# A change to a kernel

A Trainium2 kernel in raw Bass. Each change is traced through the code before it is run; then its result is given, and at the end why.

## The inputs

From the reference program:

~~~python
kernel_name = 'mk_dlrm_tower_d1_rec_r8_6dd591'
~~~

The reference program's inputs, by name, type and shape:

~~~text
dense_ctx: float32 [2048, 16]
ids: int32 [2048, 39]
tbl_0: float32 [1000, 16]
tbl_1: float32 [1000, 16]
tbl_2: float32 [1250, 16]
tbl_3: float32 [125000, 16]
tbl_4: float32 [1250, 16]
tbl_5: float32 [1000, 16]
tbl_6: float32 [1250, 16]
tbl_7: float32 [1000, 16]
tbl_8: float32 [12500, 16]
tbl_9: float32 [1000, 16]
tbl_10: float32 [1000, 16]
tbl_11: float32 [1250, 16]
tbl_12: float32 [12500, 16]
tbl_13: float32 [1250, 16]
tbl_14: float32 [1000, 16]
tbl_15: float32 [12500, 16]
tbl_16: float32 [125000, 16]
tbl_17: float32 [125000, 16]
tbl_18: float32 [12500, 16]
tbl_19: float32 [12500, 16]
tbl_20: float32 [125000, 16]
tbl_21: float32 [125000, 16]
tbl_22: float32 [1000, 16]
tbl_23: float32 [12500, 16]
tbl_24: float32 [12500, 16]
tbl_25: float32 [125000, 16]
tbl_26: float32 [125000, 16]
tbl_27: float32 [12500, 16]
tbl_28: float32 [125000, 16]
tbl_29: float32 [1250, 16]
tbl_30: float32 [12500, 16]
tbl_31: float32 [12500, 16]
tbl_32: float32 [1000, 16]
tbl_33: float32 [1000, 16]
tbl_34: float32 [125000, 16]
tbl_35: float32 [12500, 16]
tbl_36: float32 [125000, 16]
tbl_37: float32 [1250, 16]
tbl_38: float32 [125000, 16]
W_top1: float32 [208, 512]
b_top1: float32 [512]
W_top2: float32 [512, 256]
b_top2: float32 [256]
W_top3: float32 [256, 1]
L0_rec_W0: float32 [1521, 128]
L0_rec_W1: float32 [2496, 128]
~~~

## The kernel

This version passes the check below. Parts that the changes do not touch are left out, as marked.

~~~python
import concourse.bass as bass
from concourse import mybir
from contextlib import ExitStack
P = 128
B = 2048
F = 39
D = 16
L = 128
H = L // 2
TILES = B // P
HALVES = 2
UNITS = TILES * HALVES
DH = D // HALVES
C = DH * P
BANK = 512
SH = 3
ROWS0 = SH * F
PRODUCTS0 = ((0, 0), (1, 0), (0, 1), (1, 1), (0, 2), (1, 2))
STEPS0 = len(PRODUCTS0) + 1
TURNED = (0, 17)
EXTRA = (63, 72)
HALF_A = ((11, 49), (29, 15))
HALF_B = ((29, 10), (1, 39), (8, 15))
HROWS = P // 2
WRAP = 6
RING = SH * 59 + 1
FQ = 9
STEPS1 = 2 + 2 * FQ
LAYS = 1 + FQ
STEPS = STEPS0 + STEPS1
# ... lines 31 to 35 left out
AFTER = (0, 2, 4, 6, 8, 10, 12)
NZ = 4
NS = 3
NX = 6
M1, M2 = 512, 256
K1, K2 = M1 // P, M2 // P
CH = B // BANK
CHUNKS = (0, 2, 1, 3)
DENSE = 16
QUAD = P // 4
FP = mybir.dt.float32
FR = mybir.dt.float32r
U32 = mybir.dt.uint32
ALU = mybir.AluOpType
ACT = mybir.ActivationFunctionType
def turn_before(u):
    return 13 if u == 0 else 3
def lay_parts(n):
    return sum(2 if k % LAYS == 0 else 4 for k in range(n % NX, n + 1, NX))
def at0(u, s):
    return s if u == 0 else STEPS0 + STEPS * (u - 1) + AFTER[s] + 1 + s
def at1(u, s):
    return STEPS0 + STEPS * u + s + (sum(a < s for a in AFTER) if u < UNITS - 1 else 0)
WHOLE_AT = sorted([at0(u, s) for u in range(UNITS) for s in WHOLE0] + [at1(u, s) for u in range(UNITS) for s in WHOLE1])
SPLIT_AT = sorted([at0(u, s) for u in range(UNITS) for s in SPLIT0] + [at1(u, s) for u in range(UNITS) for s in SPLIT1])
WHOLE_NO = {place: n for n, place in enumerate(WHOLE_AT)}
SPLIT_NO = {place: n for n, place in enumerate(SPLIT_AT)}
def tower(nc, ids, tables, ident_in, dense_t, w0_a, w0_b, w1_whole, w1_split, top, top_small, y):
    ctx = ExitStack()
    with ctx:
        def sb(name, shape, dt=FP):
            return ctx.enter_context(nc.sbuf_tensor(name, shape, dt))
        loop = ExitStack()
        def sb_loop(name, shape):
            return loop.enter_context(nc.sbuf_tensor(name, shape, FP))
        def sem(name):
            return ctx.enter_context(nc.semaphore(name))
        x_rows = nc.dram_tensor("x_rows", [UNITS, RING, C], FP, kind="Internal").ap()
        ident = sb("ident", [P, P])
        ids_all = sb("ids_all", [P, TILES, F], U32)
        bases = sb("bases", [P, 2 * C])
        x_ring = sb("x_ring", [P, C])
        x_lay = sb("x_lay", [P, NX * C])
        x_last = sb("x_last", [P, BANK])
        h_pair = sb("h_pair", [P, C])
        h_half = sb("h_half", [P, BANK])
        z_hi = [sb(f"z_hi{n}", [P, C], FR) for n in range(NS)]
        z_lo = [sb(f"z_lo{n}", [P, C], FR) for n in range(NS)]
        r0 = sb("r0", [P, 2 * C])
        r1 = sb("r1", [P, 2 * C])
        w0 = sb("w0", [P, STEPS0, L])
        w0_hi = sb("w0_hi", [P, len(SPLIT0), L], FR)
# ... lines 88 to 97 left out
        emb = [sb_loop(f"emb{n}", [P, (F + WRAP) * D]) for n in range(2)]
        emb_spread = sb_loop("emb_spread", [P, DH, SH * (P // SH + 1)])
        h_quad = [[sb_loop(f"h_quad{n}_{k}", [P, C]) for k in range(2)] for n in range(2)]
# ... lines 101 to 106 left out
        for n in range(2):
            feat_hi.append(sb(f"feat_hi{n}", [P, C], FR))
            feat_lo.append(sb(f"feat_lo{n}", [P, C], FR))
        hid1_hi = [sb(f"hid1_hi{n}", [P, 2 * C], FR) for n in range(2)]
        hid1_lo = [sb(f"hid1_lo{n}", [P, 2 * C], FR) for n in range(2)]
        def half(t, u):
            return t[:, (u % 2) * C:(u % 2 + 1) * C]
        base = [bases[:, c * C:(c + 1) * C] for c in range(2)]
        more = [x_ring[:, :], x_more[:, 0:C], x_more[:, C:2 * C]]
        def lay(u, m):
            n = (LAYS * u + m) % NX
            return x_lay[:, n * C:(n + 1) * C]
        w0_raw_a = r0[:, 0:STEPS0 * L].rearrange("p (s l) -> p s l", s=STEPS0)
        w0_raw_b = r0[:, C:C + STEPS0 * L].rearrange("p (s l) -> p s l", s=STEPS0)
        w1_raw = r1[:, 0:len(SPLIT1) * L].rearrange("p (s l) -> p s l", s=len(SPLIT1))
        w_top = [bases[:, :], x_ring[:, 0:M1]]
        wt1c = [t[:, 0:M1] for t in (w_top_hi, w_top_lo)]
        wt1d = [[t[:, a:a + M1] for t in (w_top_hi, w_top_lo)] for a in (M1, 2 * C)]
        wt2 = [t[:, 2 * M1:2 * C] for t in (w_top_hi, w_top_lo)]
# ... lines 126 to 131 left out
        psA = ctx.enter_context(nc.psum_tensor("psA", [P, 2 * C], FP))
        psB = ctx.enter_context(nc.psum_tensor("psB", [P, 2 * C], FP))
# ... lines 134 to 138 left out
        w0_hi_made = sem("w0_hi_made")
        w0_lo_made = sem("w0_lo_made")
        w1_loaded = sem("w1_loaded")
        w1_raw_loaded = sem("w1_raw_loaded")
        w1_hi_made = sem("w1_hi_made")
        w1_lo_made = sem("w1_lo_made")
        small_loaded = sem("small_loaded")
        top_loaded = sem("top_loaded")
        gathered = [sem(f"gathered{n}") for n in range(2)]
        wrapped = sem("wrapped")
        spread = sem("spread")
        x_turned = sem("x_turned")
        x_kept = sem("x_kept")
        x_stored = sem("x_stored")
        base_loaded = [sem(f"base{n}_loaded") for n in range(2)]
        more_loaded = [sem(f"more{n}_loaded") for n in range(1, 3)]
        half_a_loaded = sem("half_a_loaded")
        half_b_loaded = sem("half_b_loaded")
        lay_loaded = [sem(f"lay_loaded{n}") for n in range(NX)]
# ... lines 158 to 174 left out
        hid1_hi_made = sem("hid1_hi_made")
        hid1_lo_made = sem("hid1_lo_made")
        top1_done = sem("top1_done")
        top1_kept = sem("top1_kept")
        top2_done = sem("top2_done")
        top2_kept = sem("top2_kept")
        top3_done = sem("top3_done")
        y_kept = sem("y_kept")
        y_stored = sem("y_stored")
        block = ctx.enter_context(nc.Block())
        @block.sync
        def _(sp):
            def load_base(u, c):
                if u >= 1:
                    sp.wait_ge(z_made, at0(u - 1, 4 + c) + 1)
                first = SH * TURNED[c]
                src = x_rows[u, first:first + ROWS0:SH, :].unsqueeze(1).to_broadcast([F, SH, C])
                sp.dma_start(base[c][0:ROWS0, :], src).then_inc(base_loaded[c], 16)
                sp.dma_start(base[c][ROWS0:P, :], x_rows[u, EXTRA[c]:EXTRA[c] + P - ROWS0, :]).then_inc(base_loaded[c], 16)
            def load_more(u, t):
                if u >= 1:
                    sp.wait_ge(z_made, at0(u - 1, 2 * t + 1) + 1)
                sp.dma_start(more[t], x_rows[u, 3 * SH * t:3 * SH * t + P, :]).then_inc(more_loaded[t - 1], 16)
            def load_halves(u):
                if u >= 1:
                    sp.wait_ge(z_made, at0(u - 1, STEPS0 - 1) + 1)
                for dst, loaded, runs in ((half_a, half_a_loaded, HALF_A), (half_b, half_b_loaded, HALF_B)):
                    p = 0
                    for f, rows in runs:
                        src = x_rows[u, SH * f:SH * (f + rows - 1) + 1:SH, :]
                        for n in range(2):
                            sp.dma_start(dst[n * HROWS + p:n * HROWS + p + rows, :],
                                         src[:, n * BANK:(n + 1) * BANK]).then_inc(loaded, 16)
                        p += rows
            def load_lay(u, m):
                n = LAYS * u + m
                if n >= NX:
                    pu, pm = divmod(n - NX, LAYS)
                    sp.wait_ge(z_made, at1(pu, 2 * pm + 1 if pm else 0) + 1)
                reps = H if m == 0 else QUAD
                for a in range(P // reps):
                    row = SH * (4 * FQ + a) if m == 0 else SH * (4 * (m - 1) + a)
                    src = x_rows[u, row:row + 1, :].to_broadcast([reps, C])
                    sp.dma_start(lay(u, m)[a * reps:(a + 1) * reps, :], src).then_inc(lay_loaded[n % NX], 16)
            def load_last(u):
                if u >= 1:
                    sp.wait_ge(z_made, at1(u - 1, 1) + 1)
                for n in range(2):
                    src = x_rows[u, SH * (F - 1):SH * (F - 1) + 1, n * BANK:(n + 1) * BANK].to_broadcast([H, BANK])
                    sp.dma_start(x_last[n * H:(n + 1) * H, :], src).then_inc(last_loaded, 16)
            def body(u):
# ... lines 226 to 249 left out
                        load_lay(u + 1, m)
                if u == 0:
                    sp.wait_ge(x_stored, 32 * 2 + 32)
                    load_base(2, 0)
                    load_base(2, 1)
                    load_more(2, 1)
                    load_more(2, 2)
                    load_halves(2)
            sp.dma_start(ids_all[:, :, :], ids.bitcast(U32)).then_inc(ids_loaded, 16)
            sp.dma_start(ident[:, :], ident_in).then_inc(ident_loaded, 16)
            sp.dma_start(w0_raw_a, w0_a).then_inc(w0_loaded, 16)
            sp.dma_start(w0_raw_b, w0_b).then_inc(w0_loaded, 16)
            sp.dma_start(w1_raw, w1_split).then_inc(w1_raw_loaded, 16)
            sp.dma_start(w1[:, :, :], w1_whole).then_inc(w1_loaded, 16)
            sp.dma_start(small[:, :], top_small).then_inc(small_loaded, 16)
            sp.dma_start(feat_d[0:H, 0:B // 2], dense_t[0]).then_inc(dense_loaded, 16)
            sp.dma_start(feat_d[H:P, B // 2:B], dense_t[1]).then_inc(dense_loaded, 16)
            sp.wait_ge(x_stored, 32)
            load_base(0, 0)
            load_base(0, 1)
            load_more(0, 1)
            load_more(0, 2)
            load_halves(0)
            load_lay(0, 0)
            load_last(0)
            load_lay(0, 1)
            load_lay(0, 2)
            sp.wait_ge(x_stored, 64)
            load_base(1, 0)
            load_base(1, 1)
            load_more(1, 1)
            load_lay(0, 3)
            load_more(1, 2)
# ... lines 283 to 285 left out
            for u in range(UNITS):
                body(u)
                if u == UNITS - 2:
                    sp.wait_ge(z_made, at0(UNITS - 1, STEPS0 - 1) + 1)
                    sp.dma_start(bases[:, :], top[:, 0:2 * C]).then_inc(top_loaded, 16)
                    sp.dma_start(w_top[1], top[:, 2 * C:]).then_inc(top_loaded, 16)
            sp.wait_ge(y_kept, CH)
            y_tiles = y.rearrange("(q n b) o -> n o q b", n=2, b=P)
            for n in range(2):
                part = y_row[n].rearrange("o (q b) -> o q b", b=P)
                sp.dma_start(y_tiles[n], part).then_inc(y_stored, 16)
            sp.wait_ge(y_stored, 32)
        @block.gpsimd
        def _(pool):
            pool.wait_ge(ids_loaded, 16)
            for t in range(TILES):
                if t >= 2:
                    pool.wait_ge(spread, 2 * t - 2)
                for f in range(F):
                    nc.gpsimd.indirect_dma_start(emb[t % 2][:, f * D:(f + 1) * D], None, tables[f],
                                                 bass.IndirectOffsetOnAxis(ids_all[:, t, f:f + 1], 0)).then_inc(gathered[t % 2], 16)
        @block.tensor
        def _(pe):
            def turn_x(u):
                pe.wait_ge(spread, u + 1)
                if u >= 2:
                    pe.wait_ge(relu0_done, u - 1)
                for d in range(DH):
                    last = nc.tensor.transpose(half(psA, u)[:, d * P:(d + 1) * P], emb_spread[:, d, 0:P], ident[:, :])
                last.then_inc(x_turned, 1)
            def product(ps, place, k, w, first, last):
                pe.wait_ge(z_made, place + 1)
                for c in range(C // BANK):
                    cs = slice(c * BANK, (c + 1) * BANK)
                    mm = nc.tensor.matmul(ps[:, cs], w, z[WHOLE_NO[place] % NZ][0:k, cs], start=first, stop=last)
                mm.then_inc(z_used, 1)
            def half_product(ps, place, w, last):
                pe.wait_ge(z_made, place + 1)
                for n in range(2):
                    rows = slice(n * HROWS, (n + 1) * HROWS)
                    mm = nc.tensor.matmul(ps[:, n * BANK:(n + 1) * BANK], w[rows, :],
                                          z[WHOLE_NO[place] % NZ][rows, 0:BANK], start=False, stop=last)
                mm.then_inc(z_used, 1)
            def split_product(ps, place, k, w_hi, w_lo, first, last):
                n = SPLIT_NO[place]
                pe.wait_ge(z_hi_made, n + 1)
                for c in range(C // BANK):
                    cs = slice(c * BANK, (c + 1) * BANK)
                    nc.tensor.matmul(ps[:, cs], w_hi, z_hi[n % NS][0:k, cs], start=first, stop=False)
                for c in range(C // BANK):
                    cs = slice(c * BANK, (c + 1) * BANK)
                    nc.tensor.matmul(ps[:, cs], w_lo, z_hi[n % NS][0:k, cs], start=False, stop=False)
                pe.wait_ge(z_lo_made, n + 1)
                for c in range(C // BANK):
                    cs = slice(c * BANK, (c + 1) * BANK)
                    mm = nc.tensor.matmul(ps[:, cs], w_hi, z_lo[n % NS][0:k, cs], start=False, stop=last)
                mm.then_inc(z_used, 1)
            def step0(u, s):
                if s == 0:
                    pe.wait_ge(x_kept, u + 1)
                if s == STEPS0 - 1:
                    half_product(half(psA, u), at0(u, s), w0[:, ORDER0.index(s), :], True)
                elif s in SPLIT0:
                    n = SPLIT0.index(s)
                    split_product(half(psA, u), at0(u, s), P, w0_hi[:, n, :], w0_lo[:, n, :], s == 0, False)
                else:
                    product(half(psA, u), at0(u, s), P, w0[:, ORDER0.index(s), :], s == 0, False)
            def step1(u, s):
                if s == 0 and u >= 2:
                    pe.wait_ge(relu1_done, u - 1)
                if s == 1:
                    half_product(half(psB, u), at1(u, s), w1[:, WHOLE1.index(s), :], False)
                elif s in SPLIT1:
                    n = SPLIT1.index(s)
                    split_product(half(psB, u), at1(u, s), P, w1_hi[:, n, :], w1_lo[:, n, :], s == 0, s == STEPS1 - 1)
                else:
                    product(half(psB, u), at1(u, s), P, w1[:, WHOLE1.index(s), :], s == 0, s == STEPS1 - 1)
            pe.wait_ge(ident_loaded, 16)
            turn_x(0)
            turn_x(1)
            pe.wait_ge(w0_made, 1)
            pe.wait_ge(w0_lo_made, 1)
            for s in range(STEPS0):
                step0(0, s)
            pe.wait_ge(w1_loaded, 16)
            pe.wait_ge(w1_lo_made, 1)
            for u in range(UNITS):
                for s in range(STEPS1):
                    if s == turn_before(u) and u + 2 < UNITS:
                        turn_x(u + 2)
                    step1(u, s)
                    if s in AFTER and u + 1 < UNITS:
                        step0(u + 1, AFTER.index(s))
            def three(ps, w_hi, w_lo, hi, lo, first, last):
                nc.tensor.matmul(ps, w_hi, hi, start=first, stop=False)
                nc.tensor.matmul(ps, w_lo, hi, start=False, stop=False)
                return nc.tensor.matmul(ps, w_hi, lo, start=False, stop=last)
            def top1(i):
                c = CHUNKS[i]
                pe.wait_ge(feat_hi_made, i + 1)
                pe.wait_ge(feat_lo_made, i + 1)
                for m in range(K1):
                    if i:
                        pe.wait_ge(top1_kept, (i - 1) * K1 + m + 1)
                    ms = slice(m * P, (m + 1) * P)
                    for k, (w_hi, w_lo) in enumerate((wt1c, wt1d[2 * c // CH])):
                        cs = slice(k * BANK, (k + 1) * BANK)
                        mm = three(psA[:, m * BANK:(m + 1) * BANK], w_hi[:, ms], w_lo[:, ms],
                                   feat_hi[i % 2][:, cs], feat_lo[i % 2][:, cs], k == 0, k == 1)
                    mm.then_inc(top1_done, 1)
            pe.wait_ge(top_hi_made, 2)
            pe.wait_ge(top_lo_made, 2)
            pe.wait_ge(small_loaded, 16)
            top1(0)
            for i in range(CH):
                if i + 1 < CH:
                    top1(i + 1)
                for k in range(2):
                    pe.wait_ge(hid1_hi_made, 2 * i + k + 1)
                    pe.wait_ge(hid1_lo_made, 2 * i + k + 1)
                    for m in range(K2):
                        if i and k == 0:
                            pe.wait_ge(top2_kept, (i - 1) * K2 + m + 1)
                        for n in range(2):
                            ws = slice((2 * k + n) * M2 + m * P, (2 * k + n) * M2 + (m + 1) * P)
# ... lines 411 to 413 left out
                        if k:
                            mm.then_inc(top2_done, 1)
                if i == 0:
                    pe.wait_ge(relu1_done, UNITS)
                else:
                    pe.wait_ge(y_kept, i)
                for k in range(K2):
                    pe.wait_ge(top2_kept, i * K2 + k + 1)
                    mm = nc.tensor.matmul(psB[0:1, K2 * BANK:(K2 + 1) * BANK], wt3[:, k:k + 1], hid2[i % 2][:, k, :],
                                          start=(k == 0), stop=(k == K2 - 1))
                mm.then_inc(top3_done, 1)
        @block.scalar
        def _(act):
            def wrap(t):
                act.wait_ge(gathered[t % 2], 16 * F * (t // 2) + 16 * F)
                nc.scalar.activation(emb[t % 2][:, F * D:], emb[t % 2][:, 0:WRAP * D], ACT.Copy).then_inc(wrapped, 1)
            def spread_x(u):
                act.wait_ge(wrapped, u // 2 + 1)
                if u >= 1:
                    act.wait_ge(x_turned, u)
                e = emb[u // 2 % 2][:, :]
                src = bass.AP(e.tensor, e.offset + DH * (u % 2), [list(e.ap[0]), [1, DH], [D, P // SH + 1], [D, SH]])
                dst = emb_spread[:, :, :].rearrange("p d (f b) -> p d f b", b=SH)
                nc.scalar.activation(dst, src, ACT.Copy).then_inc(spread, 1)
            def keep_x(u):
                act.wait_ge(x_turned, u + 1)
                if u >= 1:
                    act.wait_ge(x_stored, 32 * u)
                    act.wait_ge(z_made, at0(u - 1, 1) + 1)
                nc.scalar.activation(x_ring[:, :], half(psA, u), ACT.Copy).then_inc(x_kept, 1)
                act.wait_ge(x_kept, u + 1)
                act.dma_start(x_rows[u, 0:P, :], x_ring[:, :]).then_inc(x_stored, 16)
                act.dma_start(x_rows[u, P:RING, :], x_ring[P - ROWS0:RING - ROWS0, :]).then_inc(x_stored, 16)
            def relu0(u):
                act.wait_ge(z_used, at0(u, STEPS0 - 1) + 1)
                h = half(psA, u)
                if u >= 1:
                    act.wait_ge(z_made, at1(u - 1, 1) + 1)
                for n in range(2):
                    op = nc.scalar.activation(h_pair[n * H:(n + 1) * H, :], h[0:H, :], ACT.Relu)
                op.then_inc(h_pair_made, 1)
                for n in range(2):
                    op = nc.scalar.activation(h_half[n * H:(n + 1) * H, :], h[0:H, n * BANK:(n + 1) * BANK], ACT.Relu)
                op.then_inc(h_half_made, 1)
                if u >= 2:
                    act.wait_ge(z_made, at1(u - 2, STEPS1 - 1) + 1)
                for k in range(2):
                    for n in range(4):
                        op = nc.scalar.activation(h_quad[u % 2][k][n * QUAD:(n + 1) * QUAD, :],
                                                  h[k * QUAD:(k + 1) * QUAD, :], ACT.Relu)
                    op.then_inc(h_quad_made[k], 1)
                if u >= 4:
                    act.wait_ge(sum0_done, u // 4 * 2)
                rows = slice(0, H) if u % 4 >= 2 else slice(H, P)
                nc.scalar.activation(half(r0, u)[rows, :], h[H:P, :], ACT.Relu).then_inc(relu0_done, 1)
            def relu1(u):
                act.wait_ge(z_used, at1(u, STEPS1 - 1) + 1)
                if u >= 2:
                    act.wait_ge(sum1_done, u // 2)
                nc.scalar.activation(half(r1, u), half(psB, u), ACT.Relu).then_inc(relu1_done, 1)
            def high(place, k):
                n = SPLIT_NO[place]
                act.wait_ge(z_made, place + 1)
                if n >= NS:
                    act.wait_ge(z_used, SPLIT_AT[n - NS] + 1)
                nc.scalar.activation(z_hi[n % NS][0:k, :], z_split[n % NS][0:k, :], ACT.Copy).then_inc(z_hi_made, 1)
# ... lines 480 to 486 left out
                        keep_x(u + 2)
                    if s in SPLIT1:
                        high(at1(u, s), P)
                    if s in AFTER and AFTER.index(s) in SPLIT0 and u + 1 < UNITS:
                        high(at0(u + 1, AFTER.index(s)), P)
                    if s == 7 and u >= 1:
                        relu1(u - 1)
                if u + 1 < UNITS:
                    relu0(u + 1)
            act.wait_ge(w0_made, 1)
            nc.scalar.activation(w0_hi[:, :, :], w0[:, 0:len(SPLIT0), :], ACT.Copy).then_inc(w0_hi_made, 1)
            act.wait_ge(w1_raw_loaded, 16)
            nc.scalar.activation(w1_hi[:, :, :], w1_raw, ACT.Copy).then_inc(w1_hi_made, 1)
            wrap(0)
            spread_x(0)
            keep_x(0)
            spread_x(1)
            high(at0(0, SPLIT0[0]), P)
            keep_x(1)
# ... lines 506 to 510 left out
            def feat_high(i):
# ... lines 512 to 515 left out
                if i == 1:
                    act.wait_ge(sum0_done, TILES)
                if i >= 2:
                    act.wait_ge(top1_done, (i - 1) * K1)
# ... lines 520 to 562 left out
        def _(dve):
            def make(place, cols, a, b):
                if place in SPLIT_NO:
                    n = SPLIT_NO[place]
                    if n >= NS:
                        dve.wait_ge(z_lo_made, n - NS + 1)
                    out = z_split[n % NS]
                else:
                    n = WHOLE_NO[place]
                    if n >= NZ:
                        dve.wait_ge(z_used, WHOLE_AT[n - NZ] + 1)
                    out = z[n % NZ]
                nc.vector.tensor_tensor(out[:, 0:cols], a[:, 0:cols], b[:, 0:cols], ALU.mult).then_inc(z_made, 1)
            def low(place, k):
                n = SPLIT_NO[place]
                dve.wait_ge(z_hi_made, n + 1)
                if n >= NS:
                    dve.wait_ge(z_used, SPLIT_AT[n - NS] + 1)
                nc.vector.tensor_tensor(z_lo[n % NS][0:k, :], z_split[n % NS][0:k, :], z_hi[n % NS][0:k, :].bitcast(FP),
                                        ALU.subtract).then_inc(z_lo_made, 1)
            def step0(u, s):
                if s == STEPS0 - 1:
                    dve.wait_ge(half_a_loaded, 32 * len(HALF_A) * (u + 1))
                    dve.wait_ge(half_b_loaded, 32 * len(HALF_B) * (u + 1))
                    make(at0(u, s), BANK, half_a, half_b)
                    return
                c, t = PRODUCTS0[s]
                if s == 0:
                    dve.wait_ge(x_kept, u + 1)
                if t == 0:
                    dve.wait_ge(base_loaded[c], 32 * u + 32)
                elif c == 0:
                    dve.wait_ge(more_loaded[t - 1], 16 * u + 16)
                make(at0(u, s), C, base[c], more[t])
            def step1(u, s):
                if s == 1:
                    dve.wait_ge(last_loaded, 32 * u + 32)
                    dve.wait_ge(h_half_made, u + 1)
                    make(at1(u, s), BANK, h_half, x_last)
                    return
                m, k = divmod(s, 2)
                n = LAYS * u + m
                if k == 0:
                    dve.wait_ge(lay_loaded[n % NX], 16 * lay_parts(n))
                if s == 0:
                    dve.wait_ge(h_pair_made, u + 1)
                elif m == 1:
                    dve.wait_ge(h_quad_made[k], u + 1)
                make(at1(u, s), C, h_quad[u % 2][k] if s else h_pair, lay(u, m))
            def low_before(place):
                if place - 1 in SPLIT_NO:
                    low(place - 1, P)
            def sum_over_d(r, n):
                width = C
                for step in range(3):
                    nc.vector.tensor_tensor(r[:, 0:width], r[:, 0:width], r[:, width:2 * width], ALU.add).then_inc(sum_step, 1)
                    dve.wait_ge(sum_step, 3 * n + step + 1)
                    width //= 2
            def add_last(r, rows, feat, t, done):
                col = t % 2 * (B // 2) + t // 2 * P
                nc.vector.tensor_tensor(feat[rows, col:col + P], r[rows, 0:P], r[rows, P:2 * P], ALU.add).then_inc(done, 1)
            def sum0(q):
                dve.wait_ge(relu0_done, 4 * q + 4)
                sum_over_d(r0, 3 * q + 1)
                add_last(r0, slice(H, P), feat_d, 2 * q, sum0_done)
                add_last(r0, slice(0, H), feat_d, 2 * q + 1, sum0_done)
            def sum1(t):
                dve.wait_ge(relu1_done, 2 * t + 2)
                sum_over_d(r1, t + (t + 1) // 2)
                add_last(r1, slice(0, P), feat_c, t, sum1_done)
            def body(u):
                for s in range(STEPS1):
                    step1(u, s)
                    low_before(at1(u, s))
                    if s in AFTER and u + 1 < UNITS:
                        step0(u + 1, AFTER.index(s))
                        low_before(at0(u + 1, AFTER.index(s)))
                    if s == STEPS1 - 2 and u % 2 == 0 and u >= 2:
                        sum1(u // 2 - 1)
                    if s == STEPS1 - 2 and u % 4 == 3:
                        sum0(u // 4)
            dve.wait_ge(w0_loaded, 32)
            nc.vector.tensor_tensor(w0[:, :, :], w0_raw_a, w0_raw_b, ALU.add).then_inc(w0_made, 1)
            dve.wait_ge(w0_hi_made, 1)
            nc.vector.tensor_tensor(w0_lo[:, :, :], w0[:, 0:len(SPLIT0), :], w0_hi[:, :, :].bitcast(FP),
                                    ALU.subtract).then_inc(w0_lo_made, 1)
            dve.wait_ge(w1_hi_made, 1)
            nc.vector.tensor_tensor(w1_lo[:, :, :], w1_raw, w1_hi[:, :, :].bitcast(FP),
                                    ALU.subtract).then_inc(w1_lo_made, 1)
            for s in range(STEPS0):
                step0(0, s)
                low_before(at0(0, s))
            for u in range(UNITS):
                body(u)
            def feat_low(i):
                c = CHUNKS[i]
                cs = slice(c * BANK, (c + 1) * BANK)
                dve.wait_ge(feat_hi_made, i + 1)
                if i >= 2:
                    dve.wait_ge(top1_done, (i - 1) * K1)
                hi, lo = feat_hi[i % 2][:, :].bitcast(FP), feat_lo[i % 2]
                nc.vector.tensor_tensor(lo[:, 0:BANK], feat_c[:, cs], hi[:, 0:BANK], ALU.subtract)
                nc.vector.tensor_tensor(lo[:, BANK:], feat_d[:, cs], hi[:, BANK:], ALU.subtract).then_inc(feat_lo_made, 1)
            def hid1_low(i):
                for k in range(2):
                    dve.wait_ge(hid1_hi_made, 2 * i + k + 1)
                    if i >= 2:
                        dve.wait_ge(top2_done, (i - 1) * K2)
                    cs = slice(k * C, (k + 1) * C)
                    nc.vector.tensor_tensor(hid1_lo[i % 2][:, cs], hid1[i % 2][:, cs], hid1_hi[i % 2][:, cs].bitcast(FP),
                                            ALU.subtract).then_inc(hid1_lo_made, 1)
            dve.wait_ge(top_loaded, 32)
            dve.wait_ge(top_hi_made, 2)
            for t, cs in zip(w_top, (slice(0, 2 * C), slice(2 * C, 2 * C + M1))):
                nc.vector.tensor_tensor(w_top_lo[:, cs], t, w_top_hi[:, cs].bitcast(FP), ALU.subtract).then_inc(top_lo_made, 1)
            feat_low(0)
            sum1(TILES - 1)
# ... lines 680 to 685 left out
def kernel(**inputs):
    import numpy as np
    import concourse.bacc as bacc
    from concourse.bass_utils import run_bass_kernel_spmd
    nc = bacc.Bacc("TRN2", target_bir_lowering=False, num_devices=1)
    arrays = {}
    def given(name, value=None):
        a = np.ascontiguousarray(inputs[name] if value is None else value)
        arrays[f"in_{name}"] = a
        return nc.dram_tensor(f"in_{name}", a.shape, mybir.dt.from_np(a.dtype), kind="ExternalInput").ap()
    ids = np.asarray(inputs["ids"]).reshape(TILES, P, F).transpose(1, 0, 2)
    dense = np.zeros((2, H, B // 2), np.float32)
    dense[:, 0:DENSE] = np.asarray(inputs["dense_ctx"]).reshape(TILES // 2, 2, P, DENSE).transpose(1, 3, 0, 2).reshape(2, DENSE, B // 2)
    W0 = np.asarray(inputs["L0_rec_W0"])
    def ring(r):
        return (r // SH + r % SH) % F if r < ROWS0 else (r - ROWS0) // SH % F + (r - ROWS0) % SH
    def rows(s):
        if s == STEPS0 - 1:
            one = [(f + n) % F for f, k in HALF_A for n in range(k)]
            two = [(f + n) % F for f, k in HALF_B for n in range(k)]
            return one, two
        c, t = PRODUCTS0[s]
        one = [(p // SH + TURNED[c]) % F if p < ROWS0 else ring(EXTRA[c] + p - ROWS0) % F for p in range(P)]
        two = [ring(3 * SH * t + p) % F for p in range(P)]
        return one, two
    w0_a = np.zeros((P, STEPS0, L), np.float32)
    w0_b = np.zeros((P, STEPS0, L), np.float32)
    covered = set()
    for s in range(STEPS0):
        for p, (one, two) in enumerate(zip(*rows(s))):
            pair = (min(one, two), max(one, two))
            if pair not in covered:
                covered.add(pair)
                for q in ((p,) if s < STEPS0 - 1 else (p, p + HROWS)):
                    w0_a[q, ORDER0.index(s)] = W0[one * F + two]
                    if one != two:
                        w0_b[q, ORDER0.index(s)] = W0[two * F + one]
    assert len(covered) == F * (F + 1) // 2
    W1 = np.asarray(inputs["L0_rec_W1"])
    w1 = np.zeros((P, STEPS1, L), np.float32)
    for s in range(STEPS1):
        for p in range(P):
            if s < 2:
                f, h = 4 * FQ + (p // H if s == 0 else 2), p % H
            else:
                f, h = 4 * (s // 2 - 1) + p // QUAD, QUAD * (s % 2) + p % QUAD
            w1[p, s] = W1[f * H + h]
    W_top1 = np.asarray(inputs["W_top1"])
    top = np.zeros((P, 2 * C + M1), np.float32)
    top[:, 0:M1] = W_top1[H:H + L]
    top[0:DENSE, M1:2 * M1] = W_top1[H + L:]
    top[H:P, M1:2 * M1] = W_top1[0:H]
    top[:, 2 * M1:2 * C] = np.asarray(inputs["W_top2"]).reshape(K1, P, M2).transpose(1, 0, 2).reshape(P, K1 * M2)
    top[0:H, 2 * C:] = W_top1[0:H]
    top[H:H + DENSE, 2 * C:] = W_top1[H + L:]
    small = np.concatenate([np.asarray(inputs["b_top1"]).reshape(K1, P).T, np.asarray(inputs["b_top2"]).reshape(K2, P).T,
                            np.asarray(inputs["W_top3"]).reshape(K2, P).T], axis=1)
    y = nc.dram_tensor("out_y", (B, 1), FP, kind="ExternalOutput").ap()
    tower(nc, given("ids", ids), [given(f"tbl_{f}") for f in range(F)], given("ident", np.eye(P, dtype=np.float32)),
          given("dense", dense), given("w0_a", w0_a), given("w0_b", w0_b), given("w1_whole", w1[:, WHOLE1, :]),
          given("w1_split", w1[:, SPLIT1, :]), given("top", top), given("top_small", small), y)
    r = run_bass_kernel_spmd(nc, [arrays], core_ids=[0])
    return r.results[0]["out_y"]
~~~

## The check

Each version is built for the chip and then run in the instruction-level simulator with its race detector on. The run must end, and the outputs must be finite and agree with the reference within bounds. A version can fail by a data race, a semaphore race, a deadlock, NaN or inf, wrong values, a read of memory that it has not written, or a refusal by the build. The simulator fills memory that was never written with NaN and refuses most reads of bytes that still belong to an earlier tile. The race detector takes semaphore waits and drains, with what follows from them, as order. Queue order serves between TensorE's matmuls and transposes, except in the row-tile case below; on another engine it does not order a compute instruction's write after an earlier compute instruction's read, whatever the distance. It also counts as data races, when nothing orders them, two engines on one PSUM bank and 32-partition quadrant, reads included; two matmuls from different row tiles of one tiling mode into one bank and quadrant; and two Pool instructions in which different Q7 cores both read or both write the same 16 partitions, the cores being counted from each operand's start partition. A wait on an engine's compute instruction covers its earlier compute instructions. Most reads of SBUF or PSUM bytes last written under another tensor's name are refused, padding included.

## Change 1, to the kernel above

~~~diff
--- before.py
+++ after.py
@@ -43,15 +43,24 @@
 CHUNKS = (0, 2, 1, 3)
 DENSE = 16
 QUAD = P // 4
+HOT_TILES = 2
+HOT = 16
+HOT_BITS = (3, 3, 4, 4)
+HOT_GROUPS = len(HOT_BITS)
+HOT_F = HOT // HOT_GROUPS
+HOT_COL = [sum(HOT_F * D << b for b in HOT_BITS[:q]) for q in range(HOT_GROUPS + 1)]
 FP = mybir.dt.float32
 FR = mybir.dt.float32r
 U32 = mybir.dt.uint32
 ALU = mybir.AluOpType
 ACT = mybir.ActivationFunctionType
+AX = mybir.AxisListType
 def turn_before(u):
     return 13 if u == 0 else 3
 def lay_parts(n):
     return sum(2 if k % LAYS == 0 else 4 for k in range(n % NX, n + 1, NX))
+def gathers(t):
+    return F - (HOT if t < HOT_TILES else 0)
 def at0(u, s):
     return s if u == 0 else STEPS0 + STEPS * (u - 1) + AFTER[s] + 1 + s
 def at1(u, s):
@@ -60,7 +69,7 @@
 SPLIT_AT = sorted([at0(u, s) for u in range(UNITS) for s in SPLIT0] + [at1(u, s) for u in range(UNITS) for s in SPLIT1])
 WHOLE_NO = {place: n for n, place in enumerate(WHOLE_AT)}
 SPLIT_NO = {place: n for n, place in enumerate(SPLIT_AT)}
-def tower(nc, ids, tables, ident_in, dense_t, w0_a, w0_b, w1_whole, w1_split, top, top_small, y):
+def tower(nc, ids, tables, hot_ids, hot_tables, hot_consts, ident_in, dense_t, w0_a, w0_b, w1_whole, w1_split, top, top_small, y):
     ctx = ExitStack()
     with ctx:
         def sb(name, shape, dt=FP):
@@ -73,6 +82,11 @@
         x_rows = nc.dram_tensor("x_rows", [UNITS, RING, C], FP, kind="Internal").ap()
         ident = sb("ident", [P, P])
         ids_all = sb("ids_all", [P, TILES, F], U32)
+        hot_own = sb("hot_own", [P, HOT_TILES, HOT], U32)
+        hot_low = sb("hot_low", [P, HOT_TILES, HOT], U32)
+        hot_lowf = sb("hot_lowf", [P, HOT_TILES, HOT])
+        hot_mask = [sb(f"hot_mask{b}", [P, HOT_TILES, HOT // 2, 1 << b]) for b in HOT_BITS[1:3]]
+        hot_const = sb("hot_const", [P, P + 1 + 16])
         bases = sb("bases", [P, 2 * C])
         x_ring = sb("x_ring", [P, C])
         x_lay = sb("x_lay", [P, NX * C])
@@ -113,6 +127,15 @@
             return t[:, (u % 2) * C:(u % 2 + 1) * C]
         base = [bases[:, c * C:(c + 1) * C] for c in range(2)]
         more = [x_ring[:, :], x_more[:, 0:C], x_more[:, C:2 * C]]
+        hot_tab = x_lay[:, 0:3 * C]
+        hot = x_lay[:, 3 * C:5 * C]
+        hot_part = x_lay[:, 5 * C:6 * C]
+        hot_row = [bases[:, n * C:(n + 1) * C].bitcast(U32) for n in range(2)]
+        hot_high = [x_ring[:, :].bitcast(U32), h_pair[:, :].bitcast(U32)]
+        hot_highf = [h_quad[0][n][:, :] for n in range(2)]
+        hot_ones = hot_const[:, 0:P]
+        hot_index = hot_const[:, P:P + 1]
+        hot_iota = hot_const[:, P + 1:P + 17]
         def lay(u, m):
             n = (LAYS * u + m) % NX
             return x_lay[:, n * C:(n + 1) * C]
@@ -145,6 +168,17 @@
         small_loaded = sem("small_loaded")
         top_loaded = sem("top_loaded")
         gathered = [sem(f"gathered{n}") for n in range(2)]
+        hot_ids_loaded = sem("hot_ids_loaded")
+        hot_const_loaded = sem("hot_const_loaded")
+        hot_tab_loaded = sem("hot_tab_loaded")
+        hot_cut = sem("hot_cut")
+        hot_cast = sem("hot_cast")
+        hot_masked = sem("hot_masked")
+        hot_spread = sem("hot_spread")
+        hot_made = sem("hot_made")
+        hot_found = sem("hot_found")
+        hot_read = sem("hot_read")
+        hot_kept = sem("hot_kept")
         wrapped = sem("wrapped")
         spread = sem("spread")
         x_turned = sem("x_turned")
@@ -181,6 +215,10 @@
         top3_done = sem("top3_done")
         y_kept = sem("y_kept")
         y_stored = sem("y_stored")
+        def hot_out(t, q):
+            first = HOT_COL[q] if q < 3 else 0
+            ps = psB if t or q < 3 else psA
+            return ps[:, first:first + HOT_COL[q + 1] - HOT_COL[q]]
         block = ctx.enter_context(nc.Block())
         @block.sync
         def _(sp):
@@ -256,6 +294,11 @@
                     load_more(2, 2)
                     load_halves(2)
             sp.dma_start(ids_all[:, :, :], ids.bitcast(U32)).then_inc(ids_loaded, 16)
+            for t in range(HOT_TILES):
+                for n in range(2):
+                    sp.dma_start(hot_row[t][n * H:n * H + HOT // 2, :], hot_ids[0][t, n].bitcast(U32)).then_inc(hot_ids_loaded, 16)
+            sp.dma_start(hot_own[:, :, :], hot_ids[1].bitcast(U32)).then_inc(hot_ids_loaded, 16)
+            sp.dma_start(hot_const[:, :], hot_consts).then_inc(hot_const_loaded, 16)
             sp.dma_start(ident[:, :], ident_in).then_inc(ident_loaded, 16)
             sp.dma_start(w0_raw_a, w0_a).then_inc(w0_loaded, 16)
             sp.dma_start(w0_raw_b, w0_b).then_inc(w0_loaded, 16)
@@ -270,6 +313,7 @@
             load_more(0, 1)
             load_more(0, 2)
             load_halves(0)
+            sp.wait_ge(hot_kept, HOT_TILES * HOT_GROUPS)
             load_lay(0, 0)
             load_last(0)
             load_lay(0, 1)
@@ -301,7 +345,7 @@
             for t in range(TILES):
                 if t >= 2:
                     pool.wait_ge(spread, 2 * t - 2)
-                for f in range(F):
+                for f in range(F - gathers(t), F):
                     nc.gpsimd.indirect_dma_start(emb[t % 2][:, f * D:(f + 1) * D], None, tables[f],
                                                  bass.IndirectOffsetOnAxis(ids_all[:, t, f:f + 1], 0)).then_inc(gathered[t % 2], 16)
         @block.tensor
@@ -360,8 +404,40 @@
                     split_product(half(psB, u), at1(u, s), P, w1_hi[:, n, :], w1_lo[:, n, :], s == 0, s == STEPS1 - 1)
                 else:
                     product(half(psB, u), at1(u, s), P, w1[:, WHOLE1.index(s), :], s == 0, s == STEPS1 - 1)
+            def spread_hot(t, q):
+                if q % 2 == 0:
+                    pe.wait_ge(hot_cast, 2 * t + q // 2 + 1)
+                rows = slice(q // 2 * H, q // 2 * H + HOT // 2)
+                cols = slice(q % 2 * BANK, (q % 2 + 1) * BANK)
+                if t:
+                    pe.wait_ge(hot_read, 3)
+                nc.tensor.matmul((psB if t else psA)[:, q * BANK:(q + 1) * BANK], hot_ones[rows, :], hot_highf[t][rows, cols],
+                                 start=True, stop=True).then_inc(hot_spread, 1)
+            def find_hot(t, q):
+                pe.wait_ge(hot_made, HOT_GROUPS * t + min(q + 1 + t * (q == 2), HOT_GROUPS))
+                if t == 0:
+                    pe.wait_ge(hot_tab_loaded, 16 * q + 16)
+                elif q == 3:
+                    pe.wait_ge(hot_read, HOT_GROUPS + 2)
+                width = D << HOT_BITS[q]
+                for n in range(HOT_F):
+                    f = HOT_F * q + n
+                    mm = nc.tensor.matmul(hot_out(t, q)[:, n * width:(n + 1) * width], hot[:, f * P:(f + 1) * P],
+                                          hot_tab[:, HOT_COL[q] + n * width:HOT_COL[q] + (n + 1) * width], start=True, stop=True)
+                mm.then_inc(hot_found, 1)
+            pe.wait_ge(hot_const_loaded, 16)
+            for q in range(HOT_GROUPS):
+                spread_hot(0, q)
+            for q in range(HOT_GROUPS):
+                find_hot(0, q)
+            for q in range(HOT_GROUPS):
+                spread_hot(1, q)
+            for q in range(2):
+                find_hot(1, q)
             pe.wait_ge(ident_loaded, 16)
             turn_x(0)
+            for q in range(2, HOT_GROUPS):
+                find_hot(1, q)
             turn_x(1)
             pe.wait_ge(w0_made, 1)
             pe.wait_ge(w0_lo_made, 1)
@@ -425,7 +501,9 @@
         @block.scalar
         def _(act):
             def wrap(t):
-                act.wait_ge(gathered[t % 2], 16 * F * (t // 2) + 16 * F)
+                if t < HOT_TILES:
+                    act.wait_ge(hot_kept, HOT_GROUPS * (t + 1))
+                act.wait_ge(gathered[t % 2], 16 * sum(gathers(n) for n in range(t % 2, t + 1, 2)))
                 nc.scalar.activation(emb[t % 2][:, F * D:], emb[t % 2][:, 0:WRAP * D], ACT.Copy).then_inc(wrapped, 1)
             def spread_x(u):
                 act.wait_ge(wrapped, u // 2 + 1)
@@ -493,6 +571,8 @@
                         relu1(u - 1)
                 if u + 1 < UNITS:
                     relu0(u + 1)
+            for q in range(HOT_GROUPS):
+                act.dma_start(hot_tab[:, HOT_COL[q]:HOT_COL[q + 1]], hot_tables[:, HOT_COL[q]:HOT_COL[q + 1]]).then_inc(hot_tab_loaded, 16)
             act.wait_ge(w0_made, 1)
             nc.scalar.activation(w0_hi[:, :, :], w0[:, 0:len(SPLIT0), :], ACT.Copy).then_inc(w0_hi_made, 1)
             act.wait_ge(w1_raw_loaded, 16)
@@ -641,14 +721,67 @@
                         sum1(u // 2 - 1)
                     if s == STEPS1 - 2 and u % 4 == 3:
                         sum0(u // 4)
+            def cut_hot(t):
+                for n in range(2):
+                    b = HOT_BITS[2 * n]
+                    fs = slice(n * HOT // 2, (n + 1) * HOT // 2)
+                    nc.vector.tensor_scalar(hot_low[:, t, fs], hot_own[:, t, fs], (1 << b) - 1, None, ALU.bitwise_and)
+                    rows = slice(n * H, n * H + HOT // 2)
+                    op = nc.vector.tensor_scalar(hot_high[t][rows, :], hot_row[t][rows, :], b, None, ALU.logical_shift_right)
+                op.then_inc(hot_cut, 1)
+                dve.wait_ge(hot_cut, t + 1)
+                nc.vector.tensor_copy(hot_lowf[:, t, :], hot_low[:, t, :])
+                for n in range(2):
+                    rows = slice(n * H, n * H + HOT // 2)
+                    op = nc.vector.tensor_copy(hot_highf[t][rows, :], hot_high[t][rows, :])
+                    op.then_inc(hot_cast, 1)
+            def mask_hot(t):
+                dve.wait_ge(hot_cast, 2 * t + 2)
+                for n in range(2):
+                    m = 1 << HOT_BITS[2 * n]
+                    low_bits = hot_lowf[:, t, n * HOT // 2:(n + 1) * HOT // 2].unsqueeze(2).to_broadcast([P, HOT // 2, m])
+                    each = hot_iota[:, 0:m].unsqueeze(1).to_broadcast([P, HOT // 2, m])
+                    nc.vector.tensor_tensor(hot_mask[n][:, t, :, :], low_bits, each, ALU.is_equal).then_inc(hot_masked, 1)
+            def make_hot(t, q):
+                dve.wait_ge(hot_spread, HOT_GROUPS * t + q + 1)
+                if t:
+                    dve.wait_ge(hot_found, HOT_GROUPS)
+                cols = slice(q * BANK, (q + 1) * BANK)
+                nc.vector.tensor_scalar(hot[:, cols], (psB if t else psA)[:, cols], hot_index, None, ALU.is_equal).then_inc(hot_made, 1)
+            def keep_hot(t, q):
+                dve.wait_ge(hot_found, HOT_GROUPS * t + q + 1)
+                if q == 0:
+                    dve.wait_ge(hot_masked, 2 * t + 2)
+                m = 1 << HOT_BITS[q]
+                part = hot_part[:, 0:HOT_F * m * D]
+                found = hot_out(t, q).rearrange("p (f m d) -> p f m d", f=HOT_F, m=m)
+                chosen = hot_mask[q // 2][:, t, q % 2 * HOT_F:(q % 2 + 1) * HOT_F, :].unsqueeze(3).to_broadcast([P, HOT_F, m, D])
+                nc.vector.tensor_tensor(part.rearrange("p (f m d) -> p f m d", f=HOT_F, m=m), found, chosen, ALU.mult).then_inc(hot_read, 1)
+                dve.wait_ge(hot_read, HOT_GROUPS * t + q + 1)
+                rows = emb[t][:, q * HOT_F * D:(q + 1) * HOT_F * D].rearrange("p (f d) -> p f d", f=HOT_F)
+                nc.vector.tensor_reduce(rows, part.rearrange("p (f m d) -> p f d m", f=HOT_F, m=m), AX.X, ALU.add).then_inc(hot_kept, 1)
+            dve.wait_ge(hot_ids_loaded, 32 * HOT_TILES + 16)
+            for t in range(HOT_TILES):
+                cut_hot(t)
+            dve.wait_ge(hot_const_loaded, 16)
+            for t in range(HOT_TILES):
+                mask_hot(t)
             dve.wait_ge(w0_loaded, 32)
             nc.vector.tensor_tensor(w0[:, :, :], w0_raw_a, w0_raw_b, ALU.add).then_inc(w0_made, 1)
+            for q in range(HOT_GROUPS):
+                make_hot(0, q)
             dve.wait_ge(w0_hi_made, 1)
             nc.vector.tensor_tensor(w0_lo[:, :, :], w0[:, 0:len(SPLIT0), :], w0_hi[:, :, :].bitcast(FP),
                                     ALU.subtract).then_inc(w0_lo_made, 1)
             dve.wait_ge(w1_hi_made, 1)
             nc.vector.tensor_tensor(w1_lo[:, :, :], w1_raw, w1_hi[:, :, :].bitcast(FP),
                                     ALU.subtract).then_inc(w1_lo_made, 1)
+            for t in range(HOT_TILES):
+                if t:
+                    for q in range(HOT_GROUPS):
+                        make_hot(t, q)
+                for q in range(HOT_GROUPS):
+                    keep_hot(t, q)
             for s in range(STEPS0):
                 step0(0, s)
                 low_before(at0(0, s))
@@ -693,10 +826,31 @@
         a = np.ascontiguousarray(inputs[name] if value is None else value)
         arrays[f"in_{name}"] = a
         return nc.dram_tensor(f"in_{name}", a.shape, mybir.dt.from_np(a.dtype), kind="ExternalInput").ap()
-    ids = np.asarray(inputs["ids"]).reshape(TILES, P, F).transpose(1, 0, 2)
+    tables = [np.asarray(inputs[f"tbl_{f}"]) for f in range(F)]
+    order = sorted(range(F), key=lambda f: len(tables[f]))
+    for n in range(HOT):
+        assert len(tables[order[n]]) <= P << HOT_BITS[n // HOT_F]
+    ids = np.asarray(inputs["ids"])[:, order].reshape(TILES, P, F).transpose(1, 0, 2)
+    hot_rows = np.zeros((HOT_TILES, 2, HOT // 2, HOT // 2, P), ids.dtype)
+    for t in range(HOT_TILES):
+        for n in range(HOT):
+            hot_rows[t, n // 8, n % 8, n % 8] = ids[:, t, n]
+    hot_rows = hot_rows.reshape(HOT_TILES, 2, HOT // 2, HOT // 2 * P)
+    hot_tables = np.zeros((P, HOT_COL[-1]), np.float32)
+    for n in range(HOT):
+        q = n // HOT_F
+        m = 1 << HOT_BITS[q]
+        table = np.zeros((P * m, D), np.float32)
+        table[0:len(tables[order[n]])] = tables[order[n]]
+        first = HOT_COL[q] + n % HOT_F * m * D
+        hot_tables[:, first:first + m * D] = table.reshape(P, m * D)
+    hot_consts = np.zeros((P, P + 17), np.float32)
+    hot_consts[:, 0:P] = 1
+    hot_consts[:, P] = np.arange(P)
+    hot_consts[:, P + 1:] = np.arange(16)
     dense = np.zeros((2, H, B // 2), np.float32)
     dense[:, 0:DENSE] = np.asarray(inputs["dense_ctx"]).reshape(TILES // 2, 2, P, DENSE).transpose(1, 3, 0, 2).reshape(2, DENSE, B // 2)
-    W0 = np.asarray(inputs["L0_rec_W0"])
+    W0 = np.asarray(inputs["L0_rec_W0"]).reshape(F, F, L)[order][:, order].reshape(F * F, L)
     def ring(r):
         return (r // SH + r % SH) % F if r < ROWS0 else (r - ROWS0) // SH % F + (r - ROWS0) % SH
     def rows(s):
@@ -721,7 +875,7 @@
                     if one != two:
                         w0_b[q, ORDER0.index(s)] = W0[two * F + one]
     assert len(covered) == F * (F + 1) // 2
-    W1 = np.asarray(inputs["L0_rec_W1"])
+    W1 = np.asarray(inputs["L0_rec_W1"]).reshape(F, H, L)[order].reshape(F * H, L)
     w1 = np.zeros((P, STEPS1, L), np.float32)
     for s in range(STEPS1):
         for p in range(P):
@@ -741,7 +895,9 @@
     small = np.concatenate([np.asarray(inputs["b_top1"]).reshape(K1, P).T, np.asarray(inputs["b_top2"]).reshape(K2, P).T,
                             np.asarray(inputs["W_top3"]).reshape(K2, P).T], axis=1)
     y = nc.dram_tensor("out_y", (B, 1), FP, kind="ExternalOutput").ap()
-    tower(nc, given("ids", ids), [given(f"tbl_{f}") for f in range(F)], given("ident", np.eye(P, dtype=np.float32)),
+    tower(nc, given("ids", ids), [given(f"tbl_{f}") for f in order],
+          (given("hot_rows", hot_rows), given("hot_ids", ids[:, 0:HOT_TILES, 0:HOT])), given("hot_tables", hot_tables),
+          given("hot_consts", hot_consts), given("ident", np.eye(P, dtype=np.float32)),
           given("dense", dense), given("w0_a", w0_a), given("w0_b", w0_b), given("w1_whole", w1[:, WHOLE1, :]),
           given("w1_split", w1[:, SPLIT1, :]), given("top", top), given("top_small", small), y)
     r = run_bass_kernel_spmd(nc, [arrays], core_ids=[0])
~~~

### Trace

1. The diff, hunk by hunk.
   - Constants: `HOT_COL` = [0, 512, 1024, 2048, 3072], `HOT_F` = 4, `gathers` = 23 for tiles 0 and 1, otherwise 39.
   - `tower` gains three arguments. New SBUF: `hot_own`, `hot_low`, `hot_lowf`, `hot_mask`, `hot_const`.
   - Aliases: `hot_tab`, `hot`, `hot_part` in `x_lay`; `hot_row` in `bases`; `hot_high` in `x_ring` and `h_pair`; `hot_highf` in `h_quad[0]`.
   - Eleven semaphores, and `hot_out` over `psA`/`psB`.
   - SP: six loads, and a `hot_kept` wait before `load_lay(0, 0)`.
   - Pool: gathers only fields 16 to 38 for tiles 0 and 1.
   - PE: `spread_hot` and `find_hot` before and around `turn_x(0)`.
   - ACT: `wrap` waits, and four `hot_tab` DMAs on one semaphore.
   - DVE: cut, mask, make and keep.
   - Host: fields sorted by table size, with weights permuted to match.

2. Host values. `hot_rows` is block diagonal: row n%8 is nonzero only in columns 128·(n%8) onward. Multiplying eight rows by ones broadcasts each id's high part to all partitions. A table reshaped to [P, m·D] puts row id at partition id>>b, group id&(m-1). `W0`, `W1`, ids and tables share `order`. Does any field mismatch? Group q uses bits 3, 3, 4, 4, and the halves use `HOT_BITS[2 * n]` = 3 and 4; these agree.

3. Loads on SP. `hot_ids_loaded` collects 4 + 1 DMAs, 80 in all, and DVE waits `32 * HOT_TILES + 16` = 80. Each eight-row slice starts at partition 0 or 64 and is written before `cut_hot` reads just those rows. `hot_const` has its own semaphore, awaited by PE and DVE. No never-written bytes are read here.

4. PSUM, tile 0. `spread_hot(0,q)` writes `psA` bank q; `make_hot(0,q)` reads it after `hot_spread` q+1. `find_hot(0,0..2)` write `psB` banks 0, 1 and 2–3. `find_hot(0,3)` writes `psA` banks 0–1 and waits `hot_made` 4, so all four reads are over. The row tiles at partitions 0 and 64 go to separate banks. Each output of `find_hot` is a single closed product, so a later `start=True` in the same bank clears bits only and leaves the data.

5. PSUM, tile 1. `spread_hot(1,q)` waits `hot_read` 3, so `keep_hot(0,0..2)` have read `psB`. `find_hot(1,q)` waits `hot_made` 5, 6, 8, 8; the q=2 term covers both banks 2 and 3. `find_hot(1,3)` reuses `psB` banks 0–1 after `hot_read` 6, the multiply of `keep_hot(1,1)`. `turn_x(0)` writes `psA` banks 0–1: its `spread` wait leads through `wrapped` to `hot_kept` 4, after the last `psA` read by `keep_hot(0,3)`. PSUM sharing is ordered.

6. Can PE and DVE block each other? DVE reaches `make_hot(1,*)` after `keep_hot(0,3)`, which needs `hot_found` 4; PE gives that before tile 1. `turn_x(0)` needs `hot_kept` 4 only, and PE then supplies `find_hot(1,2..3)`. The ACT waits on `w0_made` and `w1_raw_loaded` do not need the finds. No cycle appears in the printed code.

7. The table loads. ACT issues, with no wait between:
   `act.dma_start(hot_tab[:, HOT_COL[q]:HOT_COL[q + 1]], ...).then_inc(hot_tab_loaded, 16)` for q = 0..3.
   PE waits `hot_tab_loaded, 16 * q + 16`, so 16, 32, 48, 64. Does 16 mean that DMA 0 landed? The Trainium skill's DMA page says a DMA's increments come one by one from up to 16 engines that finish independently, and that two DMAs in flight sharing a semaphore can satisfy an earlier wait before the earlier DMA has landed. Here DMA 1 could contribute increments toward 16 while part of DMA 0 is missing. Only 64 is unambiguous, and only q = 3 waits for it. Sharing a queue gives no completion order by that page. `find_hot(0,0)`, `(0,1)` and `(0,2)` therefore have waits that different increments can meet. The other streams keep `gathered`, `base_loaded`, `more_loaded` and `lay_loaded` apart per slot, and wait for full totals. This place stays open.

8. DVE same-engine hazards. `cut_hot` then `tensor_copy`: a `hot_cut` wait stands between, and `hot_cast` precedes masking. `hot` rewritten by `make_hot(1,q)`: `hot_found` 4 closes the PE reads. What of `hot_part`? The multiply writes it, `hot_read` is awaited, then `tensor_reduce` reads it and raises `hot_kept`. The next multiply waits for `hot_found` q+1 and never for `hot_kept`.

9. Test that indirectly. For `keep_hot(0,1)`, `hot_found` 2 depends on `hot_made` 2 and the tables, all independent of the reduce of `keep_hot(0,0)`. So the multiply writes `hot_part` columns 0–511 with no order after the reduce's read. From (0,3) to (1,0), `hot_found` 5 needs `make_hot(1,0)`, issued after the reduce, so that boundary closes. (0,0)→(0,1) does not, and (1,0)→(1,1) does not either, since `hot_made` 6 precedes tile 1's reduces. This is a second fault, a write-after-read data race.

10. Aliases at the handover. SP waits `hot_kept` 8 before `load_lay(0, 0)`, ending use of `x_lay`. `load_base(0,*)` follows `x_stored` 32, which descends from `hot_kept` 4, after both cuts. `keep_x(0)` rewrites `x_ring` by the same chain. `h_pair` and `h_quad[0]` are rewritten by `relu0(0)` only after DVE's first products. `wrap` waits 16·23 = 368 for tiles 0 and 1; tile 2 waits 368 + 624. All close.

11. Weighing. Two faults remain: the partial waits on `hot_tab_loaded`, and the unprotected reuse of `hot_part`. Both are structural. The first is met at `find_hot(0,0)`, before any `keep_hot` multiply can run, since that needs `hot_found`. The forecast is a semaphore race on `hot_tab_loaded`; if the detector accepted those waits, the data race on `hot_part` would follow.

Verdict before the run: it fails with a semaphore race (chance of passing: 5 in 100).

### Result

The version failed with a semaphore race.

~~~text
SemaphoreRace: PE (I-4203) waits for semaphore $117 hot_tab_loaded >= 16, which can be met by Activation (I-8932) (incremented it to 16) and also by Activation (I-8935) (incremented it to 64): on hardware the wait may pass after either.
~~~

## Trying a fix

Step 7 found it: I-4203 is PE's `hot_tab_loaded >= 16` in `find_hot(0, 0)`; I-8932 and I-8935 are the first and last table DMAs on $117. Each DMA needs its own semaphore. The unordered `hot_part` reuse of steps 8 and 9 needs a `hot_kept` wait.

~~~diff
--- before.py
+++ after.py
@@ -171,5 +171,5 @@
         hot_ids_loaded = sem("hot_ids_loaded")
         hot_const_loaded = sem("hot_const_loaded")
-        hot_tab_loaded = sem("hot_tab_loaded")
+        hot_tab_loaded = [sem(f"hot_tab_loaded{q}") for q in range(HOT_GROUPS)]
         hot_cut = sem("hot_cut")
         hot_cast = sem("hot_cast")
@@ -417,5 +417,5 @@
                 pe.wait_ge(hot_made, HOT_GROUPS * t + min(q + 1 + t * (q == 2), HOT_GROUPS))
                 if t == 0:
-                    pe.wait_ge(hot_tab_loaded, 16 * q + 16)
+                    pe.wait_ge(hot_tab_loaded[q], 16)
                 elif q == 3:
                     pe.wait_ge(hot_read, HOT_GROUPS + 2)
@@ -573,5 +573,5 @@
                     relu0(u + 1)
             for q in range(HOT_GROUPS):
-                act.dma_start(hot_tab[:, HOT_COL[q]:HOT_COL[q + 1]], hot_tables[:, HOT_COL[q]:HOT_COL[q + 1]]).then_inc(hot_tab_loaded, 16)
+                act.dma_start(hot_tab[:, HOT_COL[q]:HOT_COL[q + 1]], hot_tables[:, HOT_COL[q]:HOT_COL[q + 1]]).then_inc(hot_tab_loaded[q], 16)
             act.wait_ge(w0_made, 1)
             nc.scalar.activation(w0_hi[:, :, :], w0[:, 0:len(SPLIT0), :], ACT.Copy).then_inc(w0_hi_made, 1)
@@ -750,4 +750,6 @@
                 nc.vector.tensor_scalar(hot[:, cols], (psB if t else psA)[:, cols], hot_index, None, ALU.is_equal).then_inc(hot_made, 1)
             def keep_hot(t, q):
+                if t or q:
+                    dve.wait_ge(hot_kept, HOT_GROUPS * t + q)
                 dve.wait_ge(hot_found, HOT_GROUPS * t + q + 1)
                 if q == 0:
~~~

Each table wait of 16 can now be met only by its own DMA, and each multiply into `hot_part` follows the previous reduce. The added DVE wait names an instruction already issued on DVE, so it closes no cycle. Three more semaphores are taken, likely within the 256 on the core, of which some are reserved. The remaining risk is a further fault that the early stop hid, in left-out lines or in the values; the printed PSUM and alias orders appear closed. Chance of passing: 82 in 100.

The patched version passed the check.

The run confirms that the version with both parts of the patch passes; the patched version was not run on a chip. The separate semaphores cure the race: a count of 16 has one source per table part, and PE may still start on an early part. The sentence "Each DMA needs its own semaphore" is too strict: one PE wait for the total of 64 in place of the four waits would also remove the race, but PE would then wait for all four parts. No run tested the `hot_kept` wait alone, so its need rests on steps 8 and 9. The printed code shows no further place to mend.

## Why change 1 failed

An increment that a wait did not count is safe when it is ordered after that wait, or after the increments that the wait counted. The second to fourth table DMAs are ordered after neither, as ACT issues all four with no wait between. The message reports this case, and the Trainium skill's page "DMA: Bandwidth & Descriptors" says that with two DMAs in flight on one semaphore a wait can pass before the earlier one has landed.

Before the change these lines did not exist. A chip would be exposed too: that page records stale partitions on trn2 from this pattern, so `find_hot` could multiply by table columns not yet landed (not run).

The trace in hindsight. The trace's forecast was right, and step 7 decided it. The result settles the doubt that the step left open.

Steps 8 and 9 named a second fault, the reuse of `hot_part` with no wait on `hot_kept`. The failing run reported only the semaphore race, and the patched version adds that wait, so no run showed the second fault. Steps 6 and 10 rest in part on left-out lines of ACT and SP.

To carry over. Where several DMAs raise one semaphore, check for each wait that every increment it does not count is ordered after the wait or after the increments it counts. If one is not, wait for the total, put a wait between the DMAs, or give each DMA its own semaphore.
